# A change to a kernel

A Trainium2 kernel in Tile for eight cores. Each change is traced through the code before it is run; then its result is given, and at the end why.

## The reference

~~~python
import numpy as np
import jax
import jax.numpy as jnp
def _softmax(x, axis=-1):
    return jax.nn.softmax(x, axis=axis)
def _gelu(x):
    return jax.nn.gelu(x, approximate=True)
def _silu(x):
    return jax.nn.silu(x)
def _sigmoid(x):
    return jax.nn.sigmoid(x)
def _layernorm(x, axis=-1, eps=1e-05):
    m = jnp.mean(x, axis=axis, keepdims=True)
    v = jnp.var(x, axis=axis, keepdims=True)
    return (x - m) / jnp.sqrt(v + eps)
def _scatter_add(tgt, idx, src, axis=0):
    return tgt.at[idx].add(src)
def _segment_sum(src, seg, n):
    return jax.ops.segment_sum(src, seg, n)
kernel_name = 'mk_recurrent_d1_jaxref_r4_e8a0e9'
def setup_float32(seed: int=0):
    np.random.seed(seed)
    _w = jnp.asarray
    def _L0_attn_setup():
        import jax, jax.numpy as jnp
        import numpy as np
        N_HEAD = 16
        WINDOW = 128
        CAUSAL = False
        def _window_attention(x, w_in, b_in, w_out, b_out):
            B, T, D = x.shape
            H = N_HEAD
            hd = D // H
            scale = 1.0 / jnp.sqrt(jnp.float32(hd))
            qkv = jnp.einsum('btd,ed->bte', x, w_in) + b_in
            q, k, v = jnp.split(qkv, 3, axis=-1)
            q = q.reshape(B, T, H, hd).transpose(0, 2, 1, 3)
            k = k.reshape(B, T, H, hd).transpose(0, 2, 1, 3)
            v = v.reshape(B, T, H, hd).transpose(0, 2, 1, 3)
            scores = jnp.einsum('bhqd,bhkd->bhqk', q, k) * scale
            idx = jnp.arange(T)
            diff = idx[:, None] - idx[None, :]
            if CAUSAL:
                allowed = (diff >= 0) & (diff <= WINDOW)
            else:
                allowed = jnp.abs(diff) <= WINDOW
            NEG = jnp.float32(-1e+30)
            scores = jnp.where(allowed[None, None, :, :], scores, NEG)
            attn = jax.nn.softmax(scores, axis=-1)
            ctx = jnp.einsum('bhqk,bhkd->bhqd', attn, v)
            ctx = ctx.transpose(0, 2, 1, 3).reshape(B, T, D)
            out = jnp.einsum('btd,ed->bte', ctx, w_out) + b_out
            return x + out
        key = jax.random.key(0)
        ks = jax.random.split(key, 5)
        B, T, D = (1, 1024, 256)
        x = jax.random.normal(ks[0], (B, T, D), dtype=jnp.float32)
        w_in = jax.random.normal(ks[1], (3 * D, D), dtype=jnp.float32) * 0.02
        b_in = jax.random.normal(ks[2], (3 * D,), dtype=jnp.float32) * 0.02
        w_out = jax.random.normal(ks[3], (D, D), dtype=jnp.float32) * 0.02
        b_out = jax.random.normal(ks[4], (D,), dtype=jnp.float32) * 0.02
        return {'x': x, 'w_in': w_in, 'b_in': b_in, 'w_out': w_out, 'b_out': b_out}
    _L0_attn_in = _L0_attn_setup()
    def _L0_ffn_setup():
        import jax, jax.numpy as jnp
        import numpy as np
        B, S, H, I, E = (2, 1024, 256, 128, 8)
        key = jax.random.key(0)
        ks = jax.random.split(key, 5)
        scale_h = 1.0 / np.sqrt(H)
        scale_i = 1.0 / np.sqrt(I)
        return {'hidden_states': jax.random.normal(ks[0], (B, S, H), dtype=jnp.float32), 'gate_w': jax.random.normal(ks[1], (E, H), dtype=jnp.float32) * scale_h, 'w_gate': jax.random.normal(ks[2], (E, I, H), dtype=jnp.float32) * scale_h, 'w_up': jax.random.normal(ks[3], (E, I, H), dtype=jnp.float32) * scale_h, 'w_down': jax.random.normal(ks[4], (E, H, I), dtype=jnp.float32) * scale_i}
    _L0_ffn_in = _L0_ffn_setup()
    _d = {'L0_attn_x': _L0_attn_in['x'], 'L0_attn_w_in': _L0_attn_in['w_in'], 'L0_attn_b_in': _L0_attn_in['b_in'], 'L0_attn_w_out': _L0_attn_in['w_out'], 'L0_attn_b_out': _L0_attn_in['b_out'], 'L0_ffn_gate_w': _L0_ffn_in['gate_w'], 'L0_ffn_w_gate': _L0_ffn_in['w_gate'], 'L0_ffn_w_up': _L0_ffn_in['w_up'], 'L0_ffn_w_down': _L0_ffn_in['w_down']}
    _x0 = _d['L0_attn_x']
    _d['L0_attn_x'] = jax.random.normal(jax.random.fold_in(jax.random.key(0), 1), (16, 512, 256), dtype=_x0.dtype)
    del _x0
    return _d
def reference_float32(L0_attn_x, L0_attn_w_in, L0_attn_b_in, L0_attn_w_out, L0_attn_b_out, L0_ffn_gate_w, L0_ffn_w_gate, L0_ffn_w_up, L0_ffn_w_down):
    def _L0_attn_ref(x, w_in, b_in, w_out, b_out):
        import jax, jax.numpy as jnp
        import numpy as np
        N_HEAD = 16
        WINDOW = 128
        CAUSAL = False
        def _window_attention(x, w_in, b_in, w_out, b_out):
            B, T, D = x.shape
            H = N_HEAD
            hd = D // H
            scale = 1.0 / jnp.sqrt(jnp.float32(hd))
            qkv = jnp.einsum('btd,ed->bte', x, w_in) + b_in
            q, k, v = jnp.split(qkv, 3, axis=-1)
            q = q.reshape(B, T, H, hd).transpose(0, 2, 1, 3)
            k = k.reshape(B, T, H, hd).transpose(0, 2, 1, 3)
            v = v.reshape(B, T, H, hd).transpose(0, 2, 1, 3)
            scores = jnp.einsum('bhqd,bhkd->bhqk', q, k) * scale
            idx = jnp.arange(T)
            diff = idx[:, None] - idx[None, :]
            if CAUSAL:
                allowed = (diff >= 0) & (diff <= WINDOW)
            else:
                allowed = jnp.abs(diff) <= WINDOW
            NEG = jnp.float32(-1e+30)
            scores = jnp.where(allowed[None, None, :, :], scores, NEG)
            attn = jax.nn.softmax(scores, axis=-1)
            ctx = jnp.einsum('bhqk,bhkd->bhqd', attn, v)
            ctx = ctx.transpose(0, 2, 1, 3).reshape(B, T, D)
            out = jnp.einsum('btd,ed->bte', ctx, w_out) + b_out
            return x + out
        return _window_attention(x, w_in, b_in, w_out, b_out)
    def _L0_ffn_ref(hidden_states, gate_w, w_gate, w_up, w_down):
        import jax, jax.numpy as jnp
        import numpy as np
        B, S, H, I, E = (2, 1024, 256, 128, 8)
        b, s, h = hidden_states.shape
        x = hidden_states.reshape(-1, h)
        logits = x @ gate_w.T
        top_v = jnp.max(logits, axis=-1)
        sel = jnp.argmax(logits, axis=-1)
        rw = jax.nn.sigmoid(top_v)
        out = jnp.zeros_like(x)
        n_exp = gate_w.shape[0]
        for e in range(n_exp):
            mask = (sel == e).astype(x.dtype)
            xs = x * (rw * mask)[:, None]
            g = xs @ w_gate[e].T
            u = xs @ w_up[e].T
            out = out + u * jax.nn.silu(g) @ w_down[e].T
        return out.reshape(b, s, h)
    x = L0_attn_x
    xn = _layernorm(x, axis=-1)
    s = _L0_attn_ref(xn, L0_attn_w_in, L0_attn_b_in, L0_attn_w_out, L0_attn_b_out)
    g = _silu(_L0_ffn_ref(xn, L0_ffn_gate_w, L0_ffn_w_gate, L0_ffn_w_up, L0_ffn_w_down))
    x = x + s * g
    return x
_drawn_inputs = setup_float32
def setup_float32(seed=0):
    import zlib
    import numpy as np
    out = dict(_drawn_inputs(seed))
    spreads = {}
    factors = {'L0_attn_w_in': 8.0, 'L0_attn_b_in': 8.0, 'L0_attn_w_out': 8.0, 'L0_attn_b_out': 8.0}
    for name, (base, spread) in spreads.items():
        noise = np.random.default_rng([zlib.crc32(name.encode()), seed]).standard_normal(out[name].shape)
        drawn = base * np.exp(spread * noise) if base else spread * noise
        out[name] = jnp.asarray(drawn.astype(out[name].dtype))
    for name, factor in factors.items():
        out[name] = (out[name] * factor).astype(out[name].dtype)
    return out
def setup_inputs():
    return {k: jnp.asarray(v).astype(jnp.bfloat16) for k, v in setup_float32(0).items()}
def reference(**inputs):
    out = reference_float32(**{k: v.astype(jnp.float32) for k, v in inputs.items()})
    return jax.tree.map(lambda v: v.astype(jnp.bfloat16), out)
~~~

## The kernel

This version passes the check below.

~~~python
from concourse import mybir, masks, bass
from concourse.libnrt import get_dma_mask_from_physical, logical_to_physical_core_id, PhysicalAddress
CORE = ("core_a", "core_b", "hbm")
BF = mybir.dt.bfloat16
F32 = mybir.dt.float32
ALU = mybir.AluOpType
ACT = mybir.ActivationFunctionType
AX = mybir.AxisListType
SYNC = mybir.DependencyInfo(mybir.DependencyClass.Sync, mybir.DependencyReason.DATA)
NT = 15
def input_shard_spec():
    return {"L0_attn_x": (CORE, None, None), "L0_ffn_w_gate": (CORE, None, None),
            "L0_ffn_w_up": (CORE, None, None), "L0_ffn_w_down": (CORE, None, None)}
def kernel(tc, ins, outs):
    nc = tc.nc
    x, out = ins["L0_attn_x"], outs[0]
    xv = x.rearrange("b (t p) d -> p (b t) d", p=128)
    ov = out.rearrange("(r b) (t p) d -> p r (b t) d", p=128, b=2)
    from contextlib import ExitStack
    with ExitStack() as es:
        const = es.enter_context(tc.sbuf_pool(name="const", bufs=1))
        work = es.enter_context(tc.sbuf_pool(name="work", bufs=2))
        ppool = es.enter_context(tc.sbuf_pool(name="pp", bufs=4))
        psA = es.enter_context(tc.psum_pool(name="psA", bufs=2))
        psB = es.enter_context(tc.psum_pool(name="psB", bufs=2))
        psM = es.enter_context(tc.psum_pool(name="psM", bufs=2))
        xs = const.tile([128, 8, 256], BF, name="xs")
        win_n = const.tile([128, 6, 256], BF, name="win_n")
        wiv = ins["L0_attn_w_in"].rearrange("(e p) d -> p e d", p=128)
        gw_n = const.tile([8, 256], BF, name="gw_n")
        we_n = const.tile([128, 6, 128], BF, name="we_n")
        wout_n = const.tile([128, 2, 256], BF, name="wout_n")
        bq_n = const.tile([128, 2], BF, name="bq_n")
        bv_n = const.tile([128, 2], BF, name="bv_n")
        bo_n = const.tile([1, 256], BF, name="bo_n")
        nc.sync.dma_start(out=xs[:, 0:2, :], in_=xv[:, 0:2, :])
        nc.scalar.dma_start(out=win_n[:, 0:4, :], in_=wiv[:, 0:4, :])
        nc.sync.dma_start(out=xs[:, 2:4, :], in_=xv[:, 2:4, :])
        nc.scalar.dma_start(out=bq_n[:], in_=ins["L0_attn_b_in"][0:256].rearrange("(e p) -> p e", p=128))
        nc.sync.dma_start(out=xs[:, 4:8, :], in_=xv[:, 4:8, :])
        nc.scalar.dma_start(out=gw_n[:], in_=ins["L0_ffn_gate_w"][:, :])
        nc.sync.dma_start(out=we_n[:, 0:2, :], in_=ins["L0_ffn_w_gate"].rearrange("o i (k d) -> i (o k) d", k=2))
        nc.scalar.dma_start(out=we_n[:, 2:4, :], in_=ins["L0_ffn_w_up"].rearrange("o i (k d) -> i (o k) d", k=2))
        nc.sync.dma_start(out=we_n[:, 4:6, :], in_=ins["L0_ffn_w_down"].rearrange("o (k p) i -> p (o k) i", p=128))
        nc.sync.dma_start(out=win_n[:, 4:6, :], in_=wiv[:, 4:6, :])
        nc.sync.dma_start(out=wout_n[:], in_=ins["L0_attn_w_out"].rearrange("(e p) d -> p e d", p=128))
        nc.sync.dma_start(out=bv_n[:], in_=ins["L0_attn_b_in"][512:768].rearrange("(e p) -> p e", p=128))
        nc.sync.dma_start(out=bo_n[:], in_=ins["L0_attn_b_out"].rearrange("(o d) -> o d", o=1))
        ident = const.tile([128, 128], BF, name="ident")
        masks.make_identity(nc, ident[:])
        shift = const.tile([128, 1], F32, name="shift")
        nc.vector.memset(shift[:], -64.0)
        ones = const.tile([128, 128], BF, name="ones")
        nc.vector.memset(ones[:], 1.0)
        mE = const.tile([128, 2], F32, name="mE")
        it = const.tile([128, 8], F32, name="it")
        nc.gpsimd.iota(it[:], [[1, 8]], base=-8, channel_multiplier=0, allow_small_or_imprecise_dtypes=True)
        pidx = const.tile([128, 1], mybir.dt.int32, name="pidx")
        nc.gpsimd.iota(pidx[:], [[0, 1]], base=0, channel_multiplier=1)
        par = const.tile([128, 1], mybir.dt.int32, name="par")
        nc.vector.tensor_scalar(par[:], pidx[:], 4, 1, ALU.logical_shift_right, ALU.bitwise_and)
        nc.vector.tensor_copy(mE[:, 1:2], par[:])
        nc.vector.tensor_scalar(mE[:, 0:1], mE[:, 1:2], -1.0, 1.0, ALU.mult, ALU.add)
        keep = const.tile([128, 2, 128], BF, name="keep")
        nc.gpsimd.affine_select(keep[:, 0, :], ones[:], pattern=[[1, 128]], compare_op=ALU.is_ge, fill=0.0, base=0, channel_multiplier=-1)
        nc.gpsimd.affine_select(keep[:, 1, :], ones[:], pattern=[[-1, 128]], compare_op=ALU.is_ge, fill=0.0, base=0, channel_multiplier=1)
        utri = const.tile([128, 128], BF, name="utri")
        nc.gpsimd.affine_select(utri[:], ones[:], pattern=[[1, 128]], compare_op=ALU.is_gt, fill=0.0, base=0, channel_multiplier=-1)
        k128 = const.tile([128, 8], F32, name="k128")
        nc.gpsimd.iota(k128[:], [[128, 8]], base=0, channel_multiplier=0, allow_small_or_imprecise_dtypes=True)
        jidx = const.tile([128, NT], F32, name="jidx")
        nc.gpsimd.iota(jidx[:], [[1, NT]], base=0, channel_multiplier=0, allow_small_or_imprecise_dtypes=True)
        ltri = const.tile([128, 8, 8], F32, name="ltri")
        nc.gpsimd.memset(ltri[:], 1.0)
        nc.gpsimd.affine_select(ltri[:], ltri[:], pattern=[[1, 8], [-1, 8]], compare_op=ALU.is_gt, fill=0.0, base=0, channel_multiplier=0)
        xd = nc.dram_tensor("xd", [NT * 128, 256], BF)
        yd = nc.dram_tensor("yd", [NT * 128, 256], BF)
        zt = const.tile([128, 256], BF, name="zt")
        nc.gpsimd.memset(zt[:], 0.0)
        zero_xd = nc.gpsimd.dma_start(out=xd.rearrange("(j p) d -> p j d", p=128), in_=zt[:].unsqueeze(1).to_broadcast([128, NT, 256]))
        front = [0]
        def wtile(shape, dt):
            front[0] += 1
            if front[0] % 2 and "moe" not in stored:
                return psM.tile(shape, dt, tag="w", name="wm")
            return psB.tile(shape, dt, tag="w", name="wb")
        stored = {}
        def evac(dst, src):
            nc.vector.tensor_copy(dst, src)
        stats = const.tile([128, 8, 6], F32, name="stats")
        mv = const.tile([128, 8, 2], F32, name="mv")
        rstd = const.tile([128, 8], F32, name="rstd")
        ve = const.tile([128, 8], F32, name="ve")
        mh = const.tile([128, 8], F32, name="mh")
        nc.vector.memset(mh[:], -0.5)
        xn = const.tile([128, 8, 256], BF, name="xn")
        xT = const.tile([128, 2, 8, 128], BF, name="xT")
        xnT = const.tile([128, 2, 8, 128], BF, name="xnT")
        def tposes(dst, src, p, copy):
            ps = wtile([128, 2, 2, 128], BF)
            for j in range(2):
                for dk in range(2):
                    nc.tensor.transpose(ps[:, dk, j, :], src[:, 2 * p + j, dk * 128:(dk + 1) * 128], ident[:])
            copy(dst[:, :, 2 * p:2 * p + 2, :], ps[:])
        def stats_of(p):
            ts = slice(2 * p, 2 * p + 2)
            for t in range(2 * p, 2 * p + 2):
                nc.vector.bn_stats(stats[:, t, :], xs[:, t, :])
            for t in range(2 * p, 2 * p + 2):
                nc.vector.bn_aggr(mv[:, t, :], stats[:, t, :])
            nc.vector.tensor_scalar(ve[:, ts], mv[:, ts, 1], 1e-5, None, ALU.add)
            nc.gpsimd.tensor_tensor(rstd[:, ts], ve[:, ts], mh[:, ts], ALU.pow)
        def normalise(p):
            for t in range(2 * p, 2 * p + 2):
                nc.vector.tensor_scalar(xn[:, t, :], xs[:, t, :], mv[:, t, 0:1], rstd[:, t:t + 1], ALU.subtract, ALU.mult)
        def norm(p):
            if p < 2:
                normalise(p)
            tposes(xnT, xn, p, evac)
        def norm_w(t):
            if t in (4, 6):
                normalise(t // 2)
            xweight(t)
        winT = const.tile([128, 2, 6, 128], BF, name="winT")
        woT = const.tile([128, 2, 2, 128], BF, name="woT")
        bq = const.tile([128, 2], F32, name="bq")
        qT = const.tile([128, 2, 1024], BF, name="qT")
        kX = const.tile([128, 2, 2, 1024], BF, name="kX")
        v1 = const.tile([128, 8, 16, 17], BF, name="v1")
        nc.gpsimd.memset(v1[:, :, :, 16:17], 1.0)
        co = const.tile([1, 256], BF, name="co")
        def win_qk():
            ps = wtile([128, 2, 4, 128], BF)
            for e in (0, 2, 1, 3):
                for dk in range(2):
                    nc.tensor.transpose(ps[:, dk, e, :], win_n[:, e, dk * 128:(dk + 1) * 128], ident[:])
            nc.scalar.copy(winT[:, :, 0:4, :], ps[:])
        def win_vo():
            ps = wtile([128, 2, 4, 128], BF)
            for e in range(2):
                for dk in range(2):
                    nc.tensor.transpose(ps[:, dk, e, :], win_n[:, 4 + e, dk * 128:(dk + 1) * 128], ident[:])
                    nc.tensor.transpose(ps[:, dk, 2 + e, :], wout_n[:, e, dk * 128:(dk + 1) * 128], ident[:])
            evac(winT[:, :, 4:6, :], ps[:, :, 0:2, :])
            evac(woT[:], ps[:, :, 2:4, :])
        kfull = const.tile([128, 2, 1024], BF, name="kfull")
        def qk(p, et):
            sl = slice(256 * p, 256 * p + 256)
            xr = lambda dk: xnT[:, dk, 2 * p:2 * p + 2, :]
            ps = wtile([128, 256], F32)
            for dk in range(2):
                nc.tensor.matmul(ps[:], winT[:, dk, 2 + et, :], xr(dk), start=dk == 0, stop=dk == 1)
            pq = wtile([128, 256], F32)
            for dk in range(2):
                nc.tensor.matmul(pq[:], winT[:, dk, et, :], xr(dk), start=dk == 0, stop=dk == 1)
            if p < 2:
                nc.scalar.activation(qT[:, et, sl], pq[:], ACT.Identity, bias=bq[:, et:et + 1])
                nc.vector.tensor_scalar(kX[:, 0, et, sl], ps[:], mE[:, 0:1], None, ALU.mult)
                nc.vector.tensor_scalar(kX[:, 1, et, sl], ps[:], mE[:, 1:2], None, ALU.mult)
            else:
                nc.vector.tensor_copy(kfull[:, et, sl], ps[:])
                nc.gpsimd.tensor_scalar(kX[:, 0, et, sl], kfull[:, et, sl], mE[:, 0:1], None, ALU.mult)
                nc.gpsimd.tensor_scalar(kX[:, 1, et, sl], kfull[:, et, sl], mE[:, 1:2], None, ALU.mult)
                nc.vector.tensor_scalar(qT[:, et, sl], pq[:], bq[:, et:et + 1], None, ALU.add)
        def vproj(p):
            t = 2 * p
            ps = wtile([128, 2, 256], F32)
            for j in range(2):
                for dk in range(2):
                    nc.tensor.matmul(ps[:, j, :], xnT[:, dk, t + j, :], winT[:, dk, 4:6, :], start=dk == 0, stop=dk == 1)
            evac(v1[:, t:t + 2, :, 0:16], ps[:].rearrange("p j (h c) -> p j h c", c=16))
        def co_row():
            ps = wtile([1, 256], F32)
            for dk in range(2):
                nc.tensor.matmul(ps[:], bv_n[:, dk:dk + 1], woT[:, dk, :, :], start=dk == 0, stop=False)
            nc.tensor.matmul(ps[:], ones[0:1, 0:1], bo_n[:], start=False, stop=True)
            nc.vector.tensor_copy(co[:], ps[:])
        xw = const.tile([128, 8, 256], BF, name="xw")
        rw = const.tile([128, 8], F32, name="rw")
        slot = const.tile([128, 8], mybir.dt.uint32, name="slot")
        eid = const.tile([128, NT], mybir.dt.int32, name="eid")
        R8 = [128, 8, 8]
        gwT = const.tile([128, 2, 8], BF, name="gwT")
        def gw_t():
            psg = wtile([128, 2, 8], BF)
            for dk in range(2):
                nc.tensor.transpose(psg[:, dk, :], gw_n[:, dk * 128:(dk + 1) * 128], ident[0:8, 0:8])
            evac(gwT[:], psg[:])
        def routing():
            lg = wtile([128, 9, 8], F32)
            for t in range(8):
                for dk in range(2):
                    nc.tensor.matmul(lg[:, t, :], xT[:, dk, t, :], gwT[:, dk, :], start=dk == 0, stop=dk == 1)
            for dk in range(2):
                nc.tensor.matmul(lg[:, 8, :], ones[:], gwT[:, dk, :], start=dk == 0, stop=dk == 1)
            G = const.tile([128, 8], F32, name="G")
            nc.vector.tensor_copy(G[:], lg[:, 8, :])
            yield 500
            L = const.tile(R8, F32, name="L")
            nc.vector.tensor_tensor(L[:], G[:].unsqueeze(1).to_broadcast(R8), mv[:, :, 0:1].to_broadcast(R8), ALU.mult)
            nc.vector.tensor_tensor(L[:], lg[:, 0:8, :], L[:], ALU.subtract)
            top = const.tile([128, 8], F32, name="top")
            nc.vector.tensor_reduce(top[:], L[:], AX.X, ALU.max)
            eq = const.tile(R8, F32, name="eq")
            nc.vector.tensor_tensor(eq[:], L[:], top[:].unsqueeze(2).to_broadcast(R8), ALU.is_equal)
            nc.vector.tensor_tensor(eq[:], eq[:], it[:].unsqueeze(1).to_broadcast(R8), ALU.mult)
            first = const.tile([128, 8], F32, name="first")
            nc.vector.tensor_reduce(first[:], eq[:], AX.X, ALU.min)
            oh = const.tile(R8, BF, name="oh")
            nc.vector.tensor_tensor(oh[:], it[:].unsqueeze(1).to_broadcast(R8), first[:].unsqueeze(2).to_broadcast(R8), ALU.is_equal)
            yield 0
            rk = wtile([128, 9, 8], F32)
            nc.tensor.matmul(rk[:, 0:8, :], utri[:], oh[:], start=True, stop=False, skip_group_check=True)
            for t in range(8):
                if t == 0:
                    nc.tensor.matmul(rk[:, 8, :], ones[:], oh[:, 0, :], start=False, stop=False, skip_group_check=True)
                    nc.tensor.matmul(rk[:, 1:8, :], ones[:], oh[:, 0:1, :].to_broadcast([128, 7, 8]), start=False, stop=False, skip_group_check=True)
                else:
                    nc.tensor.matmul(rk[:, t + 1:9, :], ones[:], oh[:, t:t + 1, :].to_broadcast([128, 8 - t, 8]), start=False, stop=t == 7, skip_group_check=True)
            yield 400
            z = const.tile([128, 8], F32, name="z")
            nc.vector.tensor_tensor(z[:], top[:], rstd[:], ALU.mult)
            nc.scalar.activation(rw[:], z[:], ACT.Tanh, scale=0.5)
            nc.vector.tensor_scalar(rw[:], rw[:], 0.5, 0.5, ALU.mult, ALU.add)
            yield 0
            tot = const.tile([128, 8], F32, name="tot")
            nc.vector.tensor_copy(tot[:], rk[:, 8, :])
            tmp = const.tile(R8, F32, name="tmp")
            nc.vector.tensor_tensor(tmp[:], tot[:].unsqueeze(2).to_broadcast(R8), k128[:].unsqueeze(1).to_broadcast(R8), ALU.is_gt)
            ce = const.tile([128, 8], F32, name="ce")
            nc.vector.tensor_reduce(ce[:], tmp[:], AX.X, ALU.add)
            nc.vector.tensor_tensor(tmp[:], ltri[:], ce[:].unsqueeze(1).to_broadcast(R8), ALU.mult)
            be = const.tile([128, 8], F32, name="be")
            nc.vector.tensor_reduce(be[:], tmp[:], AX.X, ALU.add)
            b128 = const.tile([128, 8], F32, name="b128")
            nc.vector.tensor_scalar(b128[:], be[:], 128.0, None, ALU.mult)
            tmp2 = const.tile(R8, F32, name="tmp2")
            nc.vector.tensor_tensor(tmp2[:], rk[:, 0:8, :], b128[:].unsqueeze(1).to_broadcast(R8), ALU.add)
            nc.vector.tensor_tensor(tmp2[:], tmp2[:], oh[:], ALU.mult)
            sf = const.tile([128, 8], F32, name="sf")
            nc.vector.tensor_reduce(sf[:], tmp2[:], AX.X, ALU.add)
            nc.vector.tensor_copy(slot[:], sf[:])
            nc.vector.tensor_tensor(be[:], be[:], ce[:], ALU.add)
            R15 = [128, NT, 8]
            tmp3 = const.tile(R15, F32, name="tmp3")
            nc.vector.tensor_tensor(tmp3[:], jidx[:].unsqueeze(2).to_broadcast(R15), be[:].unsqueeze(1).to_broadcast(R15), ALU.is_ge)
            ef = const.tile([128, NT], F32, name="ef")
            nc.vector.tensor_reduce(ef[:], tmp3[:], AX.X, ALU.add)
            nc.vector.tensor_scalar(eid[:], ef[:], 7.0, None, ALU.min)
        scat = []
        def xweight(t):
            nc.vector.tensor_scalar(xw[:, t, :], xn[:, t, :], rw[:, t:t + 1], None, ALU.mult)
        def scatter(t):
            i = nc.gpsimd.indirect_dma_start(out=xd[:, :], out_offset=bass.IndirectOffsetOnAxis(ap=slot[:, t:t + 1], axis=0), in_=xw[:, t, :], in_offset=None)
            for p in scat:
                tc.declare_no_dep(i.ins, p.ins.name, reason="slots are unique")
            scat.append(i)
        wmine = const.tile([128, 768], BF, name="wmine")
        wall = const.tile([128, 8, 768], BF, name="wall")
        def wexp():
            ps = wtile([128, 6, 128], BF)
            for i in range(6):
                nc.tensor.transpose(ps[:, i, :], we_n[:, i, :], ident[:])
            evac(wmine[:].rearrange("p (i c) -> p i c", c=128), ps[:])
            with tc.collective(replica_groups=[list(range(8))], shared_outs=[wall[:]], sems=1) as cc:
                cc.remote_dma_broadcast_einops(wall[:], wmine[:], remote_sem=cc.sems[0], repeat="R p f -> S p R f")
                cc.wait_inc(cc.sems[0], 16, acquire=[wall[:]])
            stored['wexp'] = 1
        xsrt = const.tile([128, NT, 256], BF, name="xsrt")
        ysil = const.tile([128, NT, 256], BF, name="ysil")
        gt = const.tile([128, 8, 256], BF, name="gt")
        groups = [(0, 4), (4, 8), (8, 12), (12, 15)]
        regs = {}
        def moe_load():
            for g0, g1 in groups:
                ld = nc.sync.dma_start(out=xsrt[:, g0:g1, :], in_=xd[g0 * 128:g1 * 128, :].rearrange("(j p) d -> p j d", p=128))
                for p in scat:
                    tc.add_manual_dep(ld.ins, p.ins.name, SYNC, reason="sorted rows")
            _, vals = nc.values_load_multi_w_load_instructions(eid[0:1, 0:NT], engines=[mybir.EngineType.PE], min_val=0, max_val=7,
                                                               skip_runtime_bounds_check_because="clamped to 0..7 above")
            for j in range(NT):
                regs[j] = vals[j]
        def moe(gi):
            g0, g1 = groups[gi]
            n = g1 - g0
            ps = psM.tile([128, 2, 4, 128], BF, tag="w")
            for j in range(n):
                for dk in range(2):
                    nc.tensor.transpose(ps[:, dk, j, :], xsrt[:, g0 + j, dk * 128:(dk + 1) * 128], ident[:])
            xsT = work.tile([128, 2, 4, 128], BF, tag="xsT")
            evac(xsT[:, :, 0:n, :], ps[:, :, 0:n, :])
            yield 900
            gp = psM.tile([128, 4, 128], F32, tag="w")
            up = psM.tile([128, 4, 128], F32, tag="w")
            for j in range(n):
                yield 450
                for i, dst in enumerate((gp, up)):
                    for dk in range(2):
                        o = 256 * i + 128 * dk
                        nc.tensor.matmul(dst[:, j, :], wall[:, bass.ds(regs[g0 + j], 1), o:o + 128], xsT[:, dk, j, :], start=dk == 0, stop=dk == 1)
            yield 450
            th = work.tile([128, 4, 128], F32, tag="th")
            nc.scalar.activation(th[:, 0:n, :], gp[:, 0:n, :], ACT.Tanh, scale=0.5)
            hh = work.tile([128, 4, 128], BF, tag="hh")
            nc.vector.scalar_tensor_tensor(th[:, 0:n, :], th[:, 0:n, :], 1.0, gp[:, 0:n, :], ALU.add, ALU.mult)
            nc.vector.tensor_tensor(hh[:, 0:n, :], th[:, 0:n, :], up[:, 0:n, :], ALU.mult)
            yield 600
            yield 500
            for j0 in range(0, n, 2):
                m = min(2, n - j0)
                yp = psM.tile([128, 2, 256], F32, tag="w")
                for j in range(m):
                    nc.tensor.matmul(yp[:, j, :], hh[:, j0 + j, :], wall[:, bass.ds(regs[g0 + j0 + j], 1), 512:768], start=True, stop=True)
                yield 500
                ty = work.tile([128, 2, 256], F32, tag="ty")
                nc.scalar.activation(ty[:, 0:m, :], yp[:, 0:m, :], ACT.Tanh, scale=0.25)
                nc.vector.scalar_tensor_tensor(ysil[:, g0 + j0:g0 + j0 + m, :], ty[:, 0:m, :], 1.0, yp[:, 0:m, :], ALU.add, ALU.mult)
            nc.sync.dma_start(out=yd[g0 * 128:g1 * 128, :].rearrange("(j p) d -> p j d", p=128), in_=ysil[:, g0:g1, :])
        def gather(t):
            nc.gpsimd.indirect_dma_start(out=gt[:, t, :], out_offset=None, in_=yd[:, :], in_offset=bass.IndirectOffsetOnAxis(ap=slot[:, t:t + 1], axis=0))
        NCH = 8
        mine = [const.tile([128, 1, 256], BF, name=f"mine{i}") for i in range(NCH)]
        recv = [const.tile([128, 8, 1, 256], BF, name=f"recv{i}") for i in range(NCH)]
        P = {}
        ops = [(b, kt, et, gp, par) for b in range(2) for kt in range(4) for et in range(2) for gp in range(2) for par in range(2)]
        PS = {}
        def span(kt):
            return max(kt - 1, 0), min(kt + 2, 4)
        def score(i):
            b, kt, et, gp, par = ops[i]
            g0, g1 = span(kt)
            n = (g1 - g0) * 128
            ps = PS[i] = psA.tile([128, 2, 512], F32, tag="s", name="s")
            for j in range(2):
                r = 32 * (2 * gp + j)
                nc.tensor.matmul(ps[:, j, 0:n], kX[r:r + 32, par, et, b * 512 + kt * 128:b * 512 + kt * 128 + 128],
                                 qT[r:r + 32, et, b * 512 + g0 * 128:b * 512 + g1 * 128], start=True, stop=True)
        def expo(i, on_dve):
            b, kt, et, gp, par = ops[i]
            g0, g1 = span(kt)
            n = (g1 - g0) * 128
            if (b, kt) not in P:
                P[(b, kt)] = ppool.tile([128, 16, 384], BF, tag="P", name="P")
            Pt = P[(b, kt)]
            h0 = et * 8 + 4 * gp + par
            off = (g0 - (kt - 1)) * 128
            nc.scalar.activation(Pt[:, h0:h0 + 3:2, off:off + n], PS.pop(i)[:, :, 0:n], ACT.Exp, bias=shift[:, 0:1], scale=0.25)
            if gp == 1 and par == 1:
                hs = slice(et * 8, et * 8 + 8)
                for side in range(2):
                    if kt == 3 * side:
                        continue
                    blk = Pt[:, hs, 256 * side:256 * side + 128]
                    if on_dve and side == 1:
                        nc.vector.tensor_tensor(blk, blk, keep[:, side:side + 1, :].to_broadcast([128, 8, 128]), ALU.mult)
                    else:
                        sg = 2 * side - 1
                        nc.gpsimd.affine_select(blk, blk, pattern=[[0, 8], [-sg, 128]], compare_op=ALU.is_ge, fill=0.0, base=0, channel_multiplier=sg)
        sbuf_s = const.tile([128, 8, 256], F32, name="sbuf_s")
        ctxs = {}
        def finish_a(t):
            b, qt = t // 4, t % 4
            cp = wtile([128, 16, 17], F32)
            kts = [k for k in (qt - 1, qt, qt + 1) if 0 <= k < 4]
            for h in range(16):
                for k in kts:
                    o = (qt - (k - 1)) * 128
                    nc.tensor.matmul(cp[:, h, :], P[(b, k)][:, h, o:o + 128], v1[:, b * 4 + k, h, :], start=k == kts[0], stop=k == kts[-1])
                if h % 4 == 3:
                    yield 4 * 30 * len(kts)
            rd = work.tile([128, 16], F32, tag="rd")
            nc.vector.reciprocal(rd[:], cp[:, :, 16])
            ctx = ctxs[t] = work.tile([128, 16, 16], BF, tag="ctx", name="ctx")
            nc.vector.tensor_tensor(ctx[:], cp[:, :, 0:16], rd[:].unsqueeze(2).to_broadcast([128, 16, 16]), ALU.mult)
            yield 500
        def finish_b(t):
            cf = ctxs[t][:].rearrange("p a b -> p (a b)")
            ps = wtile([128, 2, 128], BF)
            for dk in range(2):
                nc.tensor.transpose(ps[:, dk, :], cf[:, dk * 128:(dk + 1) * 128], ident[:])
            cT = work.tile([128, 2, 128], BF, tag="cT")
            nc.vector.tensor_copy(cT[:], ps[:])
            po = wtile([128, 256], F32)
            nc.tensor.matmul(po[:], ident[:], xn[:, t, :], start=True, stop=False)
            nc.tensor.matmul(po[:], ones[0:1, :], co[:], start=False, stop=False)
            yield 500
            for dk in range(2):
                nc.tensor.matmul(po[:], cT[:, dk, :], woT[:, dk, :, :], start=False, stop=dk == 1)
            if t < SPLIT:
                nc.vector.tensor_copy(sbuf_s[:, t, :], po[:])
                stored[t] = 1
            else:
                combine(t, po[:])
            yield 500
        done = {}
        def send(cc, i):
            for arm in tc.SwitchCoreId([mybir.EngineType.Pool, mybir.EngineType.SP]):
                rank = arm.logical % 8
                base = arm.logical - rank
                phys = [logical_to_physical_core_id(base + r, arm.node_id_4, trn_type="TRN2") for r in range(8)]
                if rank == 0:
                    cc.wait_entry_barrier(synchronizes=[recv[i][:]])
                    inc = sum(bin(get_dma_mask_from_physical(phys[r], phys[0])).count("1") for r in range(1, 8))
                    cc.wait_inc(cc.sems[i], inc, acquire=[recv[i][:]])
                    nc.sync.dma_start(out=ov[:, 0, i, :], in_=mine[i][:, 0, :])
                    nc.sync.dma_start(out=ov[:, 1:8, i, :], in_=recv[i][:, 1:8, 0, :])
                else:
                    pa = PhysicalAddress.from_phys(phys[0], node_id=arm.node_id_4)
                    cc.remote_dma(recv[i][:, rank, :, :], mine[i][:], remote_sem=cc.sems[i], pid=pa.pnc,
                                  routing_id=pa.rid, dma_engine_mask=get_dma_mask_from_physical(phys[rank], phys[0]))
        def combine(t, src):
            sg = work.tile([128, 256], F32, tag="sg")
            nc.vector.scalar_tensor_tensor(sg[:], src, 0.25, gt[:, t, :], ALU.mult, ALU.mult)
            nc.vector.tensor_tensor(mine[t][:, 0, :], sg[:], xs[:, t, :], ALU.add)
            done[t] = now[0]
        SPLIT = 6
        now = [0]
        def one(cost, f, *a):
            f(*a)
            yield cost
        def both(t):
            yield from finish_a(t)
            yield 0
            yield from finish_b(t)
        E = mybir.EngineType
        with ExitStack() as ms:
            ms.enter_context(tc.manual_schedule(engines={E.PE, E.Activation}))
            r = routing()
            stats_of(0)
            nc.gpsimd.tensor_copy(bq[:], bq_n[:])
            win_qk()
            stats_of(1)
            gw_t()
            for p in range(3):
                tposes(xT, xs, p, nc.scalar.copy)
            norm(0)
            stats_of(2)
            stats_of(3)
            tposes(xT, xs, 3, nc.scalar.copy)
            qk(0, 0)
            next(r)
            score(0)
            score(1)
            qk(0, 1)
            norm(1)
            wexp()
            def route():
                yield from one(700, qk, 1, 0)
                yield from r
                yield from one(700, qk, 1, 1)
            state = dict(routed=None, loaded=None, moe=None)
            gathered, sent = {}, []
            def route_then_note():
                yield from route()
                state["routed"] = now[0]
            def moe_all():
                stored["moe"] = 1
                for g in range(4):
                    yield from moe(g)
                state["moe"] = now[0]
            bg = [(0, route_then_note()), (8, one(0, int)), (0, one(800, win_vo)), (0, one(600, vproj, 0)), (0, one(600, vproj, 1)), (0, one(300, co_row)), (0, one(1000, norm, 2)), (0, one(1000, norm, 3))]
            bg += [(0, one(700, qk, p, et)) for p in (2, 3) for et in range(2)]
            bg += [(18, both(0)), (0, one(600, vproj, 2)), (0, one(600, vproj, 3)), (26, both(1)), (34, both(2)), (35, both(3)),
                   (50, both(4)), (58, both(5))]
            cur = dict(bg=None, moe=None)
            queue = dict(bg=bg, moe=[(0, moe_all())])
            def step(name, i):
                while True:
                    if cur[name] is None:
                        if not queue[name] or queue[name][0][0] > i:
                            return None
                        cur[name] = queue[name].pop(0)[1]
                    try:
                        return next(cur[name])
                    except StopIteration:
                        cur[name] = None
            cc = None
            for i in range(64):
                now[0] = i
                expo(i, state["moe"] is not None and i < state["moe"] + 14)
                if i + 2 < 64:
                    score(i + 2)
                if state["routed"] is not None and i > state["routed"] and len(scat) < 8:
                    norm_w(len(scat))
                    scatter(len(scat))
                    if len(scat) == 8:
                        moe_load()
                        state["loaded"] = i
                elif state["moe"] is not None and i > state["moe"] and len(gathered) < 8:
                    t = len(gathered)
                    gather(t)
                    gathered[t] = i
                budget = 600
                while budget > 0:
                    used = None
                    if state["loaded"] is not None and i >= state["loaded"] + 7:
                        used = step("moe", i)
                    c = step("bg", i)
                    if c is None and used is None:
                        break
                    budget -= (c or 0) + (used or 0) + 50
                for t in range(SPLIT):
                    if t in stored and t not in done and t in gathered and i >= gathered[t] + 5:
                        combine(t, sbuf_s[:, t, :])
                        break
                if cc is None and state["loaded"] is not None:
                    cc = ms.enter_context(tc.collective(replica_groups=[list(range(8))], shared_outs=[r[:] for r in recv], sems=NCH))
                for t in range(8):
                    if t in done and t not in sent and i >= done[t] + 4:
                        send(cc, t)
                        sent.append(t)
                        break
            for name in ("moe", "bg"):
                while step(name, 99) is not None:
                    pass
            for t in range(len(gathered), 8):
                gather(t)
            for t in range(SPLIT):
                if t not in done:
                    combine(t, sbuf_s[:, t, :])
            for t in (6, 7):
                for _ in both(t):
                    pass
            for t in range(8):
                if t not in sent:
                    send(cc, t)
~~~

## The check

Each version is built for the chip and then run in the instruction-level simulator with its race detector on. The run must end, and the outputs must be finite and agree with the reference within bounds. A version can fail by a data race, a semaphore race, a deadlock, NaN or inf, wrong values, a read of memory that it has not written, or a refusal by the build. The simulator fills memory that was never written with NaN and refuses most reads of bytes that still belong to an earlier tile. Tile gives a tile its slot at its first write; tiles of one tag take their slots in the order in which the code first writes them, while other ready work may be reordered; a deadlock over slots is found when the kernel is built.

## Change 1, to the kernel above

~~~diff
--- before.py
+++ after.py
@@ -110,12 +110,15 @@
                 nc.vector.bn_aggr(mv[:, t, :], stats[:, t, :])
             nc.vector.tensor_scalar(ve[:, ts], mv[:, ts, 1], 1e-5, None, ALU.add)
             nc.gpsimd.tensor_tensor(rstd[:, ts], ve[:, ts], mh[:, ts], ALU.pow)
+        normed = set()
         def normalise(p):
+            if p in normed:
+                return
+            normed.add(p)
             for t in range(2 * p, 2 * p + 2):
                 nc.vector.tensor_scalar(xn[:, t, :], xs[:, t, :], mv[:, t, 0:1], rstd[:, t:t + 1], ALU.subtract, ALU.mult)
         def norm(p):
-            if p < 2:
-                normalise(p)
+            normalise(p)
             tposes(xnT, xn, p, evac)
         def norm_w(t):
             if t in (4, 6):
@@ -128,7 +131,7 @@
         kX = const.tile([128, 2, 2, 1024], BF, name="kX")
         v1 = const.tile([128, 8, 16, 17], BF, name="v1")
         nc.gpsimd.memset(v1[:, :, :, 16:17], 1.0)
-        co = const.tile([1, 256], BF, name="co")
+        co = const.tile([128, 256], BF, name="co")
         def win_qk():
             ps = wtile([128, 2, 4, 128], BF)
             for e in (0, 2, 1, 3):
@@ -144,24 +147,26 @@
             evac(winT[:, :, 4:6, :], ps[:, :, 0:2, :])
             evac(woT[:], ps[:, :, 2:4, :])
         kfull = const.tile([128, 2, 1024], BF, name="kfull")
-        def qk(p, et):
+        def kproj(p, et):
             sl = slice(256 * p, 256 * p + 256)
-            xr = lambda dk: xnT[:, dk, 2 * p:2 * p + 2, :]
             ps = wtile([128, 256], F32)
             for dk in range(2):
-                nc.tensor.matmul(ps[:], winT[:, dk, 2 + et, :], xr(dk), start=dk == 0, stop=dk == 1)
+                nc.tensor.matmul(ps[:], winT[:, dk, 2 + et, :], xnT[:, dk, 2 * p:2 * p + 2, :], start=dk == 0, stop=dk == 1)
+            nc.vector.tensor_copy(kfull[:, et, sl], ps[:])
+            nc.vector.tensor_scalar(kX[:, 0, et, sl], kfull[:, et, sl], mE[:, 0:1], None, ALU.mult)
+            nc.vector.tensor_scalar(kX[:, 1, et, sl], kfull[:, et, sl], mE[:, 1:2], None, ALU.mult)
+        def qproj(p, et):
+            sl = slice(256 * p, 256 * p + 256)
             pq = wtile([128, 256], F32)
             for dk in range(2):
-                nc.tensor.matmul(pq[:], winT[:, dk, et, :], xr(dk), start=dk == 0, stop=dk == 1)
+                nc.tensor.matmul(pq[:], winT[:, dk, et, :], xnT[:, dk, 2 * p:2 * p + 2, :], start=dk == 0, stop=dk == 1)
             if p < 2:
                 nc.scalar.activation(qT[:, et, sl], pq[:], ACT.Identity, bias=bq[:, et:et + 1])
-                nc.vector.tensor_scalar(kX[:, 0, et, sl], ps[:], mE[:, 0:1], None, ALU.mult)
-                nc.vector.tensor_scalar(kX[:, 1, et, sl], ps[:], mE[:, 1:2], None, ALU.mult)
             else:
-                nc.vector.tensor_copy(kfull[:, et, sl], ps[:])
-                nc.gpsimd.tensor_scalar(kX[:, 0, et, sl], kfull[:, et, sl], mE[:, 0:1], None, ALU.mult)
-                nc.gpsimd.tensor_scalar(kX[:, 1, et, sl], kfull[:, et, sl], mE[:, 1:2], None, ALU.mult)
                 nc.vector.tensor_scalar(qT[:, et, sl], pq[:], bq[:, et:et + 1], None, ALU.add)
+        def qk(p, et):
+            kproj(p, et)
+            qproj(p, et)
         def vproj(p):
             t = 2 * p
             ps = wtile([128, 2, 256], F32)
@@ -169,12 +174,13 @@
                 for dk in range(2):
                     nc.tensor.matmul(ps[:, j, :], xnT[:, dk, t + j, :], winT[:, dk, 4:6, :], start=dk == 0, stop=dk == 1)
             evac(v1[:, t:t + 2, :, 0:16], ps[:].rearrange("p j (h c) -> p j h c", c=16))
+        nc.gpsimd.memset(co[:], 0.0)
         def co_row():
             ps = wtile([1, 256], F32)
             for dk in range(2):
                 nc.tensor.matmul(ps[:], bv_n[:, dk:dk + 1], woT[:, dk, :, :], start=dk == 0, stop=False)
             nc.tensor.matmul(ps[:], ones[0:1, 0:1], bo_n[:], start=False, stop=True)
-            nc.vector.tensor_copy(co[:], ps[:])
+            nc.vector.tensor_copy(co[0:1, :], ps[:])
         xw = const.tile([128, 8, 256], BF, name="xw")
         rw = const.tile([128, 8], F32, name="rw")
         slot = const.tile([128, 8], mybir.dt.uint32, name="slot")
@@ -289,29 +295,30 @@
                     nc.tensor.transpose(ps[:, dk, j, :], xsrt[:, g0 + j, dk * 128:(dk + 1) * 128], ident[:])
             xsT = work.tile([128, 2, 4, 128], BF, tag="xsT")
             evac(xsT[:, :, 0:n, :], ps[:, :, 0:n, :])
-            yield 900
+            yield
             gp = psM.tile([128, 4, 128], F32, tag="w")
             up = psM.tile([128, 4, 128], F32, tag="w")
             for j in range(n):
-                yield 450
+                if j == 2:
+                    yield
                 for i, dst in enumerate((gp, up)):
                     for dk in range(2):
                         o = 256 * i + 128 * dk
                         nc.tensor.matmul(dst[:, j, :], wall[:, bass.ds(regs[g0 + j], 1), o:o + 128], xsT[:, dk, j, :], start=dk == 0, stop=dk == 1)
-            yield 450
+            yield
             th = work.tile([128, 4, 128], F32, tag="th")
             nc.scalar.activation(th[:, 0:n, :], gp[:, 0:n, :], ACT.Tanh, scale=0.5)
             hh = work.tile([128, 4, 128], BF, tag="hh")
             nc.vector.scalar_tensor_tensor(th[:, 0:n, :], th[:, 0:n, :], 1.0, gp[:, 0:n, :], ALU.add, ALU.mult)
             nc.vector.tensor_tensor(hh[:, 0:n, :], th[:, 0:n, :], up[:, 0:n, :], ALU.mult)
-            yield 600
-            yield 500
+            yield
+            yield
             for j0 in range(0, n, 2):
                 m = min(2, n - j0)
                 yp = psM.tile([128, 2, 256], F32, tag="w")
                 for j in range(m):
                     nc.tensor.matmul(yp[:, j, :], hh[:, j0 + j, :], wall[:, bass.ds(regs[g0 + j0 + j], 1), 512:768], start=True, stop=True)
-                yield 500
+                yield
                 ty = work.tile([128, 2, 256], F32, tag="ty")
                 nc.scalar.activation(ty[:, 0:m, :], yp[:, 0:m, :], ACT.Tanh, scale=0.25)
                 nc.vector.scalar_tensor_tensor(ysil[:, g0 + j0:g0 + j0 + m, :], ty[:, 0:m, :], 1.0, yp[:, 0:m, :], ALU.add, ALU.mult)
@@ -366,13 +373,13 @@
                 for k in kts:
                     o = (qt - (k - 1)) * 128
                     nc.tensor.matmul(cp[:, h, :], P[(b, k)][:, h, o:o + 128], v1[:, b * 4 + k, h, :], start=k == kts[0], stop=k == kts[-1])
-                if h % 4 == 3:
-                    yield 4 * 30 * len(kts)
+                if h == 7:
+                    yield
             rd = work.tile([128, 16], F32, tag="rd")
             nc.vector.reciprocal(rd[:], cp[:, :, 16])
             ctx = ctxs[t] = work.tile([128, 16, 16], BF, tag="ctx", name="ctx")
             nc.vector.tensor_tensor(ctx[:], cp[:, :, 0:16], rd[:].unsqueeze(2).to_broadcast([128, 16, 16]), ALU.mult)
-            yield 500
+            yield
         def finish_b(t):
             cf = ctxs[t][:].rearrange("p a b -> p (a b)")
             ps = wtile([128, 2, 128], BF)
@@ -380,10 +387,10 @@
                 nc.tensor.transpose(ps[:, dk, :], cf[:, dk * 128:(dk + 1) * 128], ident[:])
             cT = work.tile([128, 2, 128], BF, tag="cT")
             nc.vector.tensor_copy(cT[:], ps[:])
+            yield
             po = wtile([128, 256], F32)
             nc.tensor.matmul(po[:], ident[:], xn[:, t, :], start=True, stop=False)
-            nc.tensor.matmul(po[:], ones[0:1, :], co[:], start=False, stop=False)
-            yield 500
+            nc.tensor.matmul(po[:], ones[:], co[:], start=False, stop=False)
             for dk in range(2):
                 nc.tensor.matmul(po[:], cT[:, dk, :], woT[:, dk, :, :], start=False, stop=dk == 1)
             if t < SPLIT:
@@ -391,7 +398,7 @@
                 stored[t] = 1
             else:
                 combine(t, po[:])
-            yield 500
+            yield
         done = {}
         def send(cc, i):
             for arm in tc.SwitchCoreId([mybir.EngineType.Pool, mybir.EngineType.SP]):
@@ -420,7 +427,6 @@
             yield cost
         def both(t):
             yield from finish_a(t)
-            yield 0
             yield from finish_b(t)
         E = mybir.EngineType
         with ExitStack() as ms:
@@ -445,9 +451,9 @@
             norm(1)
             wexp()
             def route():
-                yield from one(700, qk, 1, 0)
+                yield from one(0, qk, 1, 0)
                 yield from r
-                yield from one(700, qk, 1, 1)
+                yield from one(0, qk, 1, 1)
             state = dict(routed=None, loaded=None, moe=None)
             gathered, sent = {}, []
             def route_then_note():
@@ -458,10 +464,10 @@
                 for g in range(4):
                     yield from moe(g)
                 state["moe"] = now[0]
-            bg = [(0, route_then_note()), (8, one(0, int)), (0, one(800, win_vo)), (0, one(600, vproj, 0)), (0, one(600, vproj, 1)), (0, one(300, co_row)), (0, one(1000, norm, 2)), (0, one(1000, norm, 3))]
-            bg += [(0, one(700, qk, p, et)) for p in (2, 3) for et in range(2)]
-            bg += [(18, both(0)), (0, one(600, vproj, 2)), (0, one(600, vproj, 3)), (26, both(1)), (34, both(2)), (35, both(3)),
-                   (50, both(4)), (58, both(5))]
+            bg = [(0, route_then_note())] + [(0, one(0, *f)) for f in (
+                (win_vo,), (vproj, 0), (vproj, 1), (co_row,), (norm, 2), (norm, 3), (kproj, 2, 0), (qproj, 2, 0), (qproj, 3, 0))]
+            bg += [(18, both(0))] + [(0, one(0, *f)) for f in ((kproj, 2, 1), (qproj, 2, 1), (qproj, 3, 1), (kproj, 3, 0), (kproj, 3, 1))]
+            bg += [(26, both(1)), (0, one(0, vproj, 2)), (34, both(2)), (0, one(0, vproj, 3)), (35, both(3)), (50, both(4)), (58, both(5))]
             cur = dict(bg=None, moe=None)
             queue = dict(bg=bg, moe=[(0, moe_all())])
             def step(name, i):
@@ -471,7 +477,8 @@
                             return None
                         cur[name] = queue[name].pop(0)[1]
                     try:
-                        return next(cur[name])
+                        next(cur[name])
+                        return True
                     except StopIteration:
                         cur[name] = None
             cc = None
@@ -490,15 +497,11 @@
                     t = len(gathered)
                     gather(t)
                     gathered[t] = i
-                budget = 600
-                while budget > 0:
-                    used = None
-                    if state["loaded"] is not None and i >= state["loaded"] + 7:
-                        used = step("moe", i)
-                    c = step("bg", i)
-                    if c is None and used is None:
-                        break
-                    budget -= (c or 0) + (used or 0) + 50
+                if state["loaded"] is not None and i >= state["loaded"] + 7:
+                    step("moe", i)
+                step("bg", i)
+                if i < 8:
+                    step("bg", i)
                 for t in range(SPLIT):
                     if t in stored and t not in done and t in gathered and i >= gathered[t] + 5:
                         combine(t, sbuf_s[:, t, :])
~~~

### Trace

1. Hunks in order.
 - `normalise` gains a `normed` guard, and `norm` now calls it for every p. Touches xn.
 - `co` grows from [1,256] to [128,256].
 - `qk` splits into `kproj` and `qproj`. Every kX goes through kfull on VectorE, and the GpSimd products are gone.
 - `co[:]` gets a Pool memset, and `co_row` writes row 0 only.
 - `moe`, `finish_a` and `finish_b` have fewer or moved bare yields. PSUM tiles of tag "w" live across them.
 - The `co` matmul contracts 128 rows instead of 1.
 - `route` uses cost 0, the bg list is reordered, and the `(8, one(0, int))` gate is gone.
 - `step` returns True.
 - The budget loop becomes one moe step and one bg step per trip, with a second bg step for i < 8.

2. Does `normalise` still write xn before each reader? `norm(0)` and `norm(1)` run before the loop. For p = 2, 3 the writer is whichever of `norm(p)` and `norm_w(2p)` comes first, and both call it, so either order writes before it reads. `stats_of(2)` and `stats_of(3)` precede both. The set is consulted at trace time only, so nothing runtime-dependent can skip a write. Closed by `normed.add(p)` standing directly above the write loop.

3. co. The memset covers [128,256], then `nc.vector.tensor_copy(co[0:1, :], ps[:])` overwrites row 0. The matmul `ones[:]` by `co[:]` sums co[0,:] plus 127 zero rows into each of 128 outputs, which equals the old K=1 product. Rows 1 to 127 hold memset zeros rather than unwritten bytes. Memset, copy and matmul hit one tile, so Tile orders them. A fewer-partition tile already reserves its bytes on all partitions, so space does not move.

4. kproj. PSUM goes to kfull (bf16), then times mE columns that are 0 or 1. The old p < 2 path rounded PSUM times 0/1 to bf16, so the value is the same. kfull is [128,2,1024], and p = 0, 1 use columns 0..511, in bounds. The operands are a bf16 SBUF tensor and a [128,1] fp32 pointer scalar on VectorE, all starting at partition 0, so there is no quadrant mismatch.

5. Loop, first trips. `next(r)` before the loop stopped at `yield 500`.
 - i=0: `qk(1,0)`; then r up to oh.
 - i=1: rk matmuls; then z and rw.
 - i=2: slot, eid and `qk(1,1)`; then routed=2 and win_vo.
 - i=3: vproj 0, vproj 1.
 - i=4: co_row, norm 2.
 - i=5: norm 3, kproj(2,0).
 - i=6: qproj(2,0), qproj(3,0).
 - i=7: `both(0)` is gated at 18, so None.

 Each finished generator falls through to the next item within the same `step`, so no trip is wasted.

6. Is any score traced before its qT or kX write? That would read unwritten bytes. Score n is traced at i = n-2, after that trip's expo and before its bg step.
 - score(8), kt=1 et=0, at i=6, needs qT p=1 et=0: written at i=0.
 - score(12), et=1, at i=10: `qk(1,1)` at i=2.
 - score(16), kt=2, needs kX p=1: written by the same calls.

 For b=0 every need is met.

7. From i=18 there is one step per trip. `both` yields four times: after h==7, after ctx, after cT, at the end. both(0) takes 18..21. Then kproj(2,1) 22, qproj(2,1) 23, qproj(3,1) 24, kproj(3,0) 25, kproj(3,1) 26. both(1) takes 27..30, vproj(2) 31, both(2) 34..37, vproj(3) 38, both(3) 39..42, both(4) 50..53, both(5) 58..61.

 Needs for b=1:
 - score(32) at i=30: kproj(2,0) and qproj(2,0), at 5 and 6.
 - score(36) at 34: kproj(2,1) and qproj(2,1), at 22 and 23.
 - score(40) at 38: qproj(3,0), at 6.
 - score(44) at 42: qproj(3,1), at 24.
 - score(48) at 46: kproj(3,0), at 25.
 - score(52) at 50: kproj(3,1), at 26.

 The tightest margin is 12 trips.

8. P and v1 in `finish_a`. both(0) at 18 needs P(0,1), whose expo(15) was at 15. both(1) at 27 needs expo(23). both(2) at 34 needs expo(31). both(4) at 50 needs expo(47), and v1 blocks 4, 5 from vproj(2) at 31. both(5) at 58 needs expo(55), and v1 block 6 from vproj(3) at 38. Every `P[(b, k)]` key exists at its lookup.

9. Could the P tag (bufs=4, eight tiles) deadlock with PE and ACT in program order? P(1,0) is first written at i=32 and takes P(0,0)'s slot; its last reader is both(1), matmuls at 27 and 28. P(1,1) at 40 follows both(2) at 34, 35. P(1,2) at 48 follows both(3) at 39, 40. P(1,3) at 56 also follows both(3). Each release precedes the write in program order, so no ACT exp waits on a later PE matmul.

10. PSUM tag "w". moe starts at `loaded + 7`. Scatters run from i=3 to i=10, loaded=10, so moe starts at 17 and `"moe" not in stored` then sends every wtile to psB. The last psM wtile is from i=6 or earlier and is evacuated by DVE. cp spans 18 and 19, and bg is serial, so psB has no rival. In psM, gp and up need both slots: ps is freed by evac, and yp follows the two readers of gp and up. lg is held from `next(r)` to the L subtract; the number of wtiles between is unchanged, and that DVE read needs only G, lg and mv, so it does not depend on any later PE instruction. rk has no wtile between its matmuls and tmp2.

11. Scatter inputs: norm_w(4) at i=7 and norm_w(6) at i=9 find xn written at 4 and 5. rw was traced at i=1 and slot at i=2, before scatter(0) at i=3.

12. moe length. Seven yields per group, j==2 being reached for n=4 and n=3. Groups start at 17, 24, 31, 38, and moe=45. Gathers run at 46..53, after the last yd DMA. combine t=0..3 runs at 51..54 and t=4 at 55. t=5, stored at 61, combines at 61. Sends of t=0..4 run at 55..59; 5, 6, 7 go after the loop. `cc` is opened at i=10, so it is not None.

13. Accumulation groups: po's four matmuls are now contiguous, and cp's heads start and stop one after another in their bank. A yield in the middle lets PE write other banks only. No open group is cleared.

14. The sends' Pool waits on rank 0 depend on other ranks' sends, and those need their own compute. The edit moves times only. How the collective places its ready signal is not in the printed lines.

15. Weighing. No fault was found. The riskiest access is score(52)'s read of kX p=3 et=1, traced at i=50, closed by `(kproj, 3, 1)` running at i=26. The second is the 128-row read of co, closed by `nc.gpsimd.memset(co[:], 0.0)`. The forecast is a pass, with residual doubt on slot and collective scheduling.

Verdict before the run: it passes the check (chance of passing: 90 in 100).

### Result

The version passed the check.

## Why change 1 passed

A near version produced NaN or inf:

~~~text
concourse.bass_interp.WorkerFailure: Worker process crashed during simulation: 1 (exit code 1), 2 (exit code 1), 3 (exit code 1), 4 (exit code 1), 5 (exit code 1), 6 (exit code 1), 7 (exit code 1), 8 (exit code 1)
Worker 1 raised bass_rust.NonfiniteError: wb_481 has 65536 nan elements, 100%
(The other workers' errors are in this exception's `raised`, and on stderr.)
~~~

From that version to this one:

~~~diff
--- before.py
+++ after.py
@@ -111,10 +111,13 @@
             nc.vector.tensor_scalar(ve[:, ts], mv[:, ts, 1], 1e-5, None, ALU.add)
             nc.gpsimd.tensor_tensor(rstd[:, ts], ve[:, ts], mh[:, ts], ALU.pow)
+        normed = set()
         def normalise(p):
+            if p in normed:
+                return
+            normed.add(p)
             for t in range(2 * p, 2 * p + 2):
                 nc.vector.tensor_scalar(xn[:, t, :], xs[:, t, :], mv[:, t, 0:1], rstd[:, t:t + 1], ALU.subtract, ALU.mult)
         def norm(p):
-            if p < 2:
-                normalise(p)
+            normalise(p)
             tposes(xnT, xn, p, evac)
         def norm_w(t):
~~~

Most fragile is `xn` for token tiles 4 to 7. In the starting kernel `norm(2)` and `norm(3)` wrote no `xn`; `norm_w(4)` and `norm_w(6)` did, at trips 7 and 9. The `(8, one(0, int))` gate and the 600 budget held `norm` 2 and 3 back to trips 11 and 12.

This change drops gate and budget: `norm` 2 runs at trip 4 and `norm` 3 at trip 5, before either writer. Under the old `if p < 2:` the transposes would read `xn` that nothing had written, and the simulator fills such memory with NaN.

The near version shows it: `wb_481 has 65536 nan elements, 100%`. The `tposes` tile `[128, 2, 2, 128]` has 65536 elements, and `norm(2)` makes the 24th `wtile` call, an even one, so it gets a psB tile named `wb`. The message names no instruction; this tile is the likely one, since `vproj(2)`'s equally large tile comes only at trip 31.

Here `norm` calls `normalise(p)` unconditionally, so the write precedes the read whichever caller comes first; `normed` makes the later `norm_w` call skip the rewrite. The deciding rule is Tile's: it takes dependencies from the order in which the code issues writes and reads, so the `xn` write must be issued first.

On a chip. No chip run of this version is shown, and a pass in the simulator leaves that open.

The trace in hindsight. The forecast was right. Step 2 decided it, with trips 4 and 5 from step 5 and trips 7 and 9 from step 11; step 15 nevertheless named a kX read as the riskiest access, not the `xn` read.

Step 7 is false in "The tightest margin is 12 trips": `score(36)` at trip 34 also needs `qproj(2, 1)` from trip 23, which is 11.

Step 14 is false in "The sends' Pool waits on rank 0 depend on other ranks' sends": `cc.wait_inc` by default executes nothing and holds no engine; the later output DMA that reads `recv[i]` waits for the count.

Step 14 left the ready signal to unprinted lines. The pass settles, for the simulator, the doubt on slots and collective scheduling.

To carry over. When a schedule change moves a consumer earlier, recompute the trip of each of its producers, and check that a write made by another scheduled task, such as `norm_w` for `xn`, is still issued before the first read.
